# A change to a kernel

A Trainium2 kernel in Tile. Each change is traced through the code before it is run; then its result is given, and at the end why.

## The inputs

From the reference program:

~~~python
kernel_name = 'mk_xattn_seq_d2_seqx_r4_39c4d2'
~~~

The reference program's inputs, by name, type and shape:

~~~text
x: float32 [16, 128, 512]
ctx_2048: float32 [16, 128, 512]
L0_xattn_ln1_w: float32 [512]
L0_xattn_ln1_b: float32 [512]
L0_xattn_ln2_w: float32 [512]
L0_xattn_ln2_b: float32 [512]
L0_xattn_maa_x: float32 [512]
L0_xattn_maa_w1: float32 [512, 160]
L0_xattn_maa_w2: float32 [5, 32, 512]
L0_xattn_maa_stack: float32 [1, 5, 512]
L0_xattn_time_decay: float32 [512]
L0_xattn_td_w1: float32 [512, 64]
L0_xattn_td_w2: float32 [64, 512]
L0_xattn_u: float32 [32, 16, 1]
L0_xattn_Wr: float32 [512, 512]
L0_xattn_Wk: float32 [512, 512]
L0_xattn_Wv: float32 [512, 512]
L0_xattn_Wg: float32 [512, 512]
L0_xattn_Wo: float32 [512, 512]
L0_xattn_gn_w: float32 [512]
L0_xattn_gn_b: float32 [512]
L0_xattn_ffn_maa_k: float32 [512]
L0_xattn_ffn_maa_r: float32 [512]
L0_xattn_Wfk: float32 [512, 512]
L0_xattn_Wfr: float32 [512, 512]
L0_xattn_Wfv: float32 [512, 512]
L1_xattn_Wn: float32 [128, 128]
L1_xattn_bn: float32 [128]
L1_xattn_Wm: float32 [128, 128]
L1_xattn_bm: float32 [128]
L1_xattn_Wl: float32 [128, 128]
L1_xattn_bl: float32 [128]
L1_xattn_Wo: float32 [128, 128]
L1_xattn_bo: float32 [128]
~~~

## The kernel

This version passes the check below.

~~~python
from contextlib import ExitStack, nullcontext
import concourse.bass as bass
import concourse.tile as tile
from concourse import mybir
from concourse._compat import with_exitstack
FP = mybir.dt.float32
FPR = mybir.dt.float32r
I32 = mybir.dt.int32
AF = mybir.ActivationFunctionType
ALU = mybir.AluOpType
AX = mybir.AxisListType
B, L, E, H, S = 16, 128, 512, 32, 16
EPS = 1e-5
(V_LN1W, V_LN1B, V_MAAX, V_TD, V_U, V_GNW, V_GNB, V_LN2W, V_LN2B, V_FMK, V_FMR) = range(11)
NV = 11
n = 2
G = B // n
NT = n * L
PRO = (1, 2, 4, 8, 16)
LEV = (4, 8, 16)
WOFF = {2: 0, 4: 64, 8: 96, 16: 112, 32: 120}
OFF = [0, 1, 2, 3, 4, 4]
ORDER = [3, 4, 2, 1, 0, 5]
DLY = [-0.2, 0.2, 0.0, 0.4, 0.8, 0.4]
EARLY = {0: [0, 1], 1: [2, 3], 2: [4, 5, 6, 7]}
LASTX = 2
@with_exitstack
def rwkv_xattn_kernel(ctx: ExitStack, tc: tile.TileContext, a: dict, out: bass.AP):
    nc = tc.nc
    const = ctx.enter_context(tc.tile_pool(name="const", bufs=1))
    small = ctx.enter_context(tc.tile_pool(name="small", bufs=4))
    ps = ctx.enter_context(tc.tile_pool(name="ps", bufs=1, space=bass.MemoryType.PSUM))
    dr = ctx.enter_context(tc.tile_pool(name="dr", bufs=2, space=bass.MemoryType.DRAM))
    sb = ctx.enter_context(tc.tile_pool(name="sb", bufs=2))
    sb1 = ctx.enter_context(tc.tile_pool(name="sb1", bufs=1))
    xpool = ctx.enter_context(tc.tile_pool(name="xp", bufs=2))
    PSB = dict(bx=2, c=2, pt=1, lv=1, ls=1, la=1)
    def T(tag, g=None, last=None):
        if g == G - 1 and last:
            tag = last
        return dict(tag=tag, bufs=PSB[tag])
    def load(name, shape, dt=FP):
        t = const.tile(shape, dt, name=name)
        nc.sync.dma_start(out=t, in_=a[name])
        return t
    def loadx(g):
        x = xpool.tile([128, n, 512], FP, name="x")
        nc.sync.dma_start(out=x, in_=a["x"][n * g : n * g + n].rearrange("b t e -> t b e"))
        return [x[:, b] for b in range(n)]
    def loadxn(g):
        t = [sb.tile([128, 512], FP, name="xn") for _ in range(n)]
        for b in range(n):
            nc.sync.dma_start(out=t[b], in_=a["x"][n * g + b])
        return t
    x0 = loadxn(0)
    vec = load("vec", [128, NV, 4])
    ident = load("ident", [128, 128])
    st = load("st", [128, 2, 4, B])
    w1 = load("maa_w1", [128, 4, 160])
    LATE = dict(td_w1=[128, 4, 64], td_w2=[128, 512], l1w=[128, 4, 128], l1b=[128, 4], emat=[128, 32], bdm=[128, 8, 16],
                lvm=[128, 3, 16], dgm=[128, 32])
    late = {k: const.tile(v, I32 if k in ("lvm", "dgm") else FP, name=k) for k, v in LATE.items()}
    td1, td2, l1w, l1b, emat, bdm, lvm, dgm = late.values()
    WnT, WmT, Wl, WoT = (l1w[:, i, :] for i in range(4))
    wcT = const.tile([128, 128], FP, name="wcT")
    cb = const.tile([128, 1], FP, name="cb")
    def load_late():
        for k in late:
            nc.sync.dma_start(out=late[k], in_=a[k])
        nc.vector.tensor_scalar(vec[:, V_GNW : V_GNB + 1, :], vec[:, V_GNW : V_GNB + 1, :], 0.5, None, ALU.mult)
        pc = ps.tile([128, 512], FP, name="pc", **T("ls"))
        nc.tensor.matmul(pc[:, 0:128], lhsT=Wl, rhs=WoT, start=True, stop=True)
        nc.tensor.matmul(pc[:, 128:129], lhsT=WoT, rhs=l1b[:, 2:3], start=True, stop=True)
        nc.vector.tensor_copy(wcT, pc[:, 0:128])
        nc.vector.tensor_tensor(cb, pc[:, 128:129], l1b[:, 3:4], ALU.add)
    mhalf = const.tile([128, 1], FP, name="mhalf")
    nc.gpsimd.memset(mhalf, -0.5)
    halft = const.tile([128, 1], FP, name="halft")
    nc.gpsimd.memset(halft, 0.5)
    stk = [const.tile([98, 5, 256], FPR, name=f"sk{i}") for i in range(2)]
    KX = const.tile([128, 4 * n, 8, 64], FP, name="KX")
    VX = const.tile([128, 4, 4, 128], FP, name="VX")
    AM = const.tile([128, n, 32, 32], FP, name="AM")
    PP = const.tile([128, 4, 516], FP, name="PP")
    def clear():
        for sk in stk:
            nc.gpsimd.memset(sk[96:98].bitcast(FP), 1.0)
        nc.gpsimd.memset(PP.rearrange("p a f -> p (a f)"), 0.0)
        nc.gpsimd.memset(KX.rearrange("p a h s -> p (a h s)"), 0.0)
        nc.gpsimd.memset(VX.rearrange("p c q f -> p (c q f)"), 0.0)
        nc.gpsimd.memset(AM.rearrange("p b h s -> p (b h s)"), 0.0)
    D = {}
    def rownorm(dst, xap, tag, how, ssum=None):
        sm = lambda nm, w=1: small.tile([128, w], FP, name=nm, tag=tag + nm)
        rs, nb = sm("rs"), sm("nb")
        lin = lambda o, i, scale, bias: nc.vector.tensor_scalar(o, i, scale, bias, ALU.mult, ALU.add)
        if how == "dve":
            st6, mv = sm("st6", 6), sm("mv", 2)
            nc.vector.bn_stats(st6, xap)
            nc.vector.bn_aggr(mv, st6)
            lin(nb, mv[:, 0:1], -1.0, 0.0)
            lin(rs, mv[:, 1:2], 1.0, EPS)
        else:
            if ssum is None:
                ssum = sm("su")
                nc.scalar.activation(dst, xap, AF.Identity, accum_out=ssum)
            lin(nb, ssum, -1.0 / E, 0.0)
            sq = sm("sq")
            nc.scalar.activation(dst, xap, AF.Square, bias=nb, accum_out=sq)
            lin(rs, sq, 1.0 / E, EPS)
        D["pow"] = nc.gpsimd.tensor_tensor(rs, rs, mhalf[:, 0:1], ALU.pow).ins
        nc.vector.tensor_tensor(nb, nb, rs, ALU.mult)
        nc.scalar.activation(dst, xap, AF.Identity, bias=nb, scale=rs)
    def axpb(dst, x, vi, y):
        for cc in range(4):
            nc.vector.scalar_tensor_tensor(dst[:, cc], x[:, cc], vec[:, vi, cc : cc + 1], y[:, cc], ALU.mult, ALU.add)
    w2s = const.tile([98, 5, 512], FPR, name="w2s")
    def stack_w2():
        a2 = a["maa_w2"].rearrange("p f e -> p (f e)")
        ws = w2s.rearrange("p f e -> p (f e)")
        for i in range(3):
            c = slice(1024 * i, min(1024 * i + 1024, 2560))
            w2 = sb.tile([128, 1024], FP, name="w2", tag="wb")[:, 0 : c.stop - c.start]
            for r in range(3):
                nc.sync.dma_start(out=w2[32 * r : 32 * r + 32], in_=a2[:, c])
            nc.vector.tensor_copy(ws[0:96, c], w2[0:96])
            nc.vector.tensor_tensor(ws[32:64, c], w2[32:64], ws[32:64, c].bitcast(FP), ALU.subtract)
        ms = sb.tile([128, 1024], FP, name="ms", tag="wb")[0:5]
        nc.sync.dma_start(out=ms[:, 0:512], in_=a["maa_stack"].rearrange("p f e -> (p f) e"))
        msh = sb.tile([128, 512], FPR, name="msh", tag="wb")[0:5]
        nc.vector.tensor_copy(msh, ms[:, 0:512])
        msl = sb.tile([128, 512], FPR, name="msl", tag="wc")[0:5]
        nc.vector.tensor_tensor(msl, ms[:, 0:512], msh.bitcast(FP), ALU.subtract)
        msD = dr.tile([2, 5, 512], FP, name="msD", bufs=1)
        nc.sync.dma_start(out=msD[0], in_=msh.bitcast(FP))
        nc.sync.dma_start(out=msD[1], in_=msl.bitcast(FP))
        nc.sync.dma_start(out=w2s[96:98].bitcast(FP), in_=msD)
    wvc = dr.tile([2, 128, 2, 512], FP, name="wvc", bufs=1)
    def center_wv():
        for m2 in range(2):
            wvs = sb.tile([128, 2, 512], FP, name="wvs", tag="wb")
            nc.sync.dma_start(out=wvs, in_=a["Wv"][m2])
            wv = wvs.rearrange("p m (h j) -> p (m h) j", j=16)
            mj = small.tile([128, 64], FP, name="mj", bufs=1)
            nc.vector.tensor_reduce(mj, wv, AX.X, ALU.add)
            nc.vector.tensor_scalar(mj, mj, 1.0 / S, None, ALU.mult)
            nc.vector.tensor_tensor(wv, wv, mj[:, :, None].to_broadcast([128, 64, 16]), ALU.subtract)
            nc.sync.dma_start(out=wvc[m2], in_=wvs)
    JORD = [0, 3, 1, 2, 4]
    def norm_T(xs, sidx, vw, vb, g, xT, how, ssum):
        xn = []
        for b in range(n):
            t = xs[b] if how == "dve" else sb.tile([128, 512], FP, name="xn")
            rownorm(t, xs[b], "ln", how, ssum[b])
            xn.append(t)
        nc.gpsimd.tensor_copy(xT[:, :, :, 0], st[:, sidx, :, n * g : n * g + n])
        for c0 in range(0, 4, 2):
            pt = ps.tile([128, 2, n, 128], FP, name="pt", **T("pt"))
            for c in range(2):
                for b in range(n):
                    nc.tensor.transpose(pt[:, c, b], xn[b][:, 128 * (c0 + c) : 128 * (c0 + c) + 128], ident)
            for c in range(2):
                cc = c0 + c
                nc.scalar.activation(xT[:, cc, :, 1:129], pt[:, c], AF.Identity,
                                     bias=vec[:, vb, cc : cc + 1], scale=vec[:, vw, cc : cc + 1])
    def wpair(nm, m2):
        late = nm in ("Wo", "Wfk", "Wfr", "Wfv")
        t = sb.tile([128, 2, 512], FP, name="wb", tag="wc" if late else "wb", bufs=2)
        nc.sync.dma_start(out=t, in_=wvc[m2] if nm == "Wv" else a[nm][m2])
        return t
    def proj(nm, xm, m2):
        pj = ps.tile([128, 2, NT], FP, name="pj", **T("bx"))
        wb = wpair(nm, m2).rearrange("p m (c f) -> p m c f", c=4)
        for m in range(2):
            for cc in range(4):
                nc.tensor.matmul(pj[:, m], lhsT=wb[:, m, cc, :], rhs=xm[:, cc], start=cc == 0, stop=cc == 3)
        return pj.rearrange("p c (b t) -> p c b t", b=n)
    def stageB(g):
        D.setdefault(g, {})
        yield
        x = x0 if g == 0 else loadxn(g)
        xaT = sb.tile([128, 4, n, 129], FP, name="xaT")
        norm_T(x, 1, V_LN1W, V_LN1B, g, xaT, "dve", (None, None))
        yield
        sx = sb.tile([128, 4, n, 128], FP, name="sx")
        nc.vector.tensor_tensor(sx, xaT[:, :, :, 0:128], xaT[:, :, :, 1:129], ALU.subtract)
        xq = sb1.tile([128, 4, n, 128], FP, name="xq", tag="gt")
        axpb(xq, sx, V_MAAX, xaT[:, :, :, 1:129])
        if g == 0:
            with tc.issue_after(D["pow"]):
                clear()
            stack_w2()
            load_late()
        p1 = ps.tile([128, 2, NT], FP, name="p1", **T("bx"))
        for k, f in enumerate((128, 32)):
            for cc in range(4):
                nc.tensor.matmul(p1[0:f, k], lhsT=w1[:, cc, 128 * k : 128 * k + f], rhs=xq[:, cc], start=cc == 0,
                                 stop=cc == 3)
        hl = sb1.tile([128, 2, 2, NT], FPR, name="thhl", tag="gt")
        th = sb.tile([128, 2, NT], FP, name="th", tag="xn")
        for k, f in enumerate((128, 32)):
            nc.scalar.activation(th[0:f, k], p1[0:f, k], AF.Tanh)
            nc.scalar.copy(hl[0:f, 0, k], th[0:f, k])
            nc.vector.tensor_tensor(hl[0:f, 1, k], th[0:f, k], hl[0:f, 0, k].bitcast(FP), ALU.subtract)
        sk = stk[g % 2]
        for i, f in enumerate(JORD):
            src = slice(32 * (f % 4), 32 * (f % 4) + 32)
            nc.vector.tensor_copy(sk[0:32, f], hl[src, 0, f // 4])
            nc.scalar.copy(sk[32:64, f], hl[src, 0, f // 4])
            (nc.vector.tensor_copy if i % 2 else nc.scalar.copy)(sk[64:96, f], hl[src, 1, f // 4])
        D[g].update(xaT=xaT, sx=sx)
        if g == 0:
            center_wv()
        yield
    def stageB2(g):
        d = D[g]
        xaT, sx, sk = d["xaT"], d["sx"], stk[g % 2]
        mixed = {}
        def mix(j):
            t = mixed.pop(j) if j in mixed else mix_(j)
            i = JORD.index(j)
            if i < 4:
                mixed[JORD[i + 1]] = mix_(JORD[i + 1])
            return t
        def mix_(j):
            xm = sb.tile([128, 4, n, 128], FP, name="xm", tag="xm")
            for c2 in range(2):
                px = ps.tile([128, 2, NT], FP, name="px", **T("bx"))
                for c in range(2):
                    cc = 2 * c2 + c
                    nc.tensor.matmul(px[:, c], lhsT=w2s[:, j, 128 * cc : 128 * cc + 128], rhs=sk[:, j],
                                     start=True, stop=True)
                sl = slice(2 * c2, 2 * c2 + 2)
                nc.vector.tensor_tensor(xm[:, sl], px.rearrange("p c (b t) -> p c b t", b=n), sx[:, sl], ALU.mult)
                nc.vector.tensor_tensor(xm[:, sl], xm[:, sl], xaT[:, sl, :, 1:129], ALU.add)
            return xm
        def do_w():
            xm = mix(1)
            pd = ps.tile([128, L], FP, name="pd", **T("bx"))
            for cc in range(4):
                for b in range(n):
                    nc.tensor.matmul(pd[64 * b : 64 * b + 64], lhsT=td1[:, cc, :], rhs=xm[:, cc, b], start=cc == 0,
                                     stop=cc == 3)
            dt = sb1.tile([128, L], FP, name="dt")
            nc.scalar.activation(dt, pd, AF.Tanh)
            w = sb1.tile([128, 4, n, 128], FP, name="w")
            pw = [ps.tile([128, 4, L], FP, name="pw", **T("bx")) for _ in range(n)]
            for m in range(4):
                for b in range(n):
                    f = slice(64 * b, 64 * b + 64)
                    nc.tensor.matmul(pw[b][:, m], lhsT=td2[f, 128 * m : 128 * m + 128], rhs=dt[f], start=True, stop=True)
            for m in range(4):
                for b in range(n):
                    nc.scalar.activation(w[:, m, b], pw[b][:, m], AF.Exp, bias=vec[:, V_TD, m : m + 1])
            nc.scalar.activation(w, w, AF.Exp, scale=-1.0)
            d["w"] = w
        def chan(nm, j, name):
            xm = mix(j)
            t = sb.tile([128, 4, n, 128], FP, name=name)
            for m2 in range(2):
                nc.scalar.copy(t[:, 2 * m2 : 2 * m2 + 2], proj(nm, xm, m2))
            d[name] = t
        def do_v():
            xm = mix(2)
            wbs = [wpair("Wv", m2) for m2 in range(2)]
            vt = sb.tile([128, n, 512], FP, name="vt")
            for b in range(n):
                pv = ps.tile([128, 512], FP, name="pv", **T("bx"))
                for m in range(4):
                    nc.tensor.matmul(pv, lhsT=xm[:, m, b], rhs=wbs[m // 2][:, m % 2], start=m == 0, stop=m == 3)
                nc.scalar.copy(vt[:, b], pv)
            d["vt"] = vt
            vD = d["vD"] = dr.tile([128, n, 512], FP, name="vD")
            nc.sync.dma_start(out=vD, in_=vt)
        def do_g():
            xm = mix(4)
            gt = sb1.tile([128, 4, n, 128], FP, name="gt", tag="gt")
            for m2 in range(2):
                pj4 = proj("Wg", xm, m2)
                sl = slice(2 * m2, 2 * m2 + 2)
                nc.scalar.activation(gt[:, sl], pj4, AF.Tanh, scale=0.5)
                nc.vector.scalar_tensor_tensor(gt[:, sl], gt[:, sl], 1.0, pj4, ALU.add, ALU.mult)
            gD = dr.tile([128, 4, n, 128], FP, name="gD", bufs=4)
            d["last"] = nc.sync.dma_start(out=gD, in_=gt)
            d["gD"] = gD
        for j in JORD:
            (lambda: chan("Wk", 0, "k"), do_w, do_v, lambda: chan("Wr", 3, "r"), do_g)[j]()
            yield
    def stageR(g):
        d = D[g]
        k, r, w, vt = d["k"], d["r"], d["w"], d["vt"]
        wl = sb1.tile([128, 4 * n, 124], FP, name="wl")
        src = w.rearrange("p c b t -> p (c b) t")
        for m in PRO:
            v = src.rearrange("p a (k s) -> p a k s", s=2)
            dst = wl[:, :, WOFF[2 * m] : WOFF[2 * m] + 64 // m]
            nc.vector.tensor_tensor(dst, v[:, :, :, 0], v[:, :, :, 1], ALU.mult)
            src = dst
        kf, rf = (t.rearrange("p c b t -> p (c b) t") for t in (k, r))
        s0 = sb1.tile([128, n, 4, 16], FP, name="s0")
        nc.sync.dma_start(out=s0.rearrange("p b c j -> p (b c j)"), in_=a["s0"][g])
        sm = small.tile([128, n, 4], FP, name="sm")
        nc.vector.tensor_reduce(sm, s0, AX.X, ALU.add)
        nc.vector.tensor_scalar(sm, sm, 1.0 / S, None, ALU.mult)
        nc.vector.tensor_tensor(s0, s0, sm[:, :, :, None].to_broadcast([128, n, 4, 16]), ALU.subtract)
        dg = PP.rearrange("p a (s q) -> p a s q", s=4)
        four = lambda t, b, o, k: t[:, :, b].rearrange("p a (q s) -> p a s q", s=4)[:, :, o : o + k]
        ru = sb1.tile([128, 4, n, 128], FP, name="ru", tag="at")
        for cc in range(4):
            nc.scalar.activation(ru[:, cc], r[:, cc], AF.Identity, scale=vec[:, V_U, cc : cc + 1])
        def pairs(b):
            tt = lambda o, x, y: nc.vector.tensor_tensor(o, x, y, ALU.mult)
            tt(dg[:, :, :, 0:128:4], four(ru, b, 0, 4), four(k, b, 0, 4))
            tt(dg[:, :, 0:3, 1:129:4], four(r, b, 1, 3), four(k, b, 0, 3))
            kw = sb1.tile([128, 4, 2, 32], FP, name="kw")
            tt(kw, four(k, b, 0, 2), four(w, b, 1, 2))
            tt(dg[:, :, 0:2, 2:129:4], four(r, b, 2, 2), kw)
            tt(kw[:, :, 0], kw[:, :, 0], w[:, :, b, 2:128:4])
            tt(dg[:, :, 0, 3:129:4], r[:, :, b, 3:128:4], kw[:, :, 0])
            pq = ps.tile([128, 512], FP, name="pq", **T("lv"))
            for cc in range(4):
                nc.tensor.matmul(pq[32 * cc : 32 * cc + 32], lhsT=emat, rhs=PP[:, cc, 0:512], start=True, stop=True)
            pc = sb1.tile([128, 512], FP, name="pc4", tag="kt")
            nc.scalar.copy(pc, pq)
            p4 = ps.tile([128, 4, 4, 32], FP, name="p4", **T("pt"))
            for q in range(4):
                nc.tensor.transpose(p4[:, q].rearrange("p c h -> p (c h)"), pc[:, 128 * q : 128 * q + 128], ident)
            for cc in range(4):
                nc.vector.copy_predicated(
                    AM[:, b, 8 * cc : 8 * cc + 8].rearrange("p h (q s) -> p h q s", s=4),
                    dgm.rearrange("p (q s) -> p q s", s=4)[:, None].to_broadcast([128, 8, 8, 4]),
                    p4[:, :, cc, 0:8].rearrange("p s h -> p h s")[:, :, None].to_broadcast([128, 8, 8, 4]))
        def expand(li):
            m = LEV[li]
            ks = sb1.tile([128, 4 * n, 64], FP, name="ks", tag="sq")
            nc.scalar.copy(ks.rearrange("p a (q m) -> p a q m", m=m),
                           kf.rearrange("p a (q s m) -> p a q s m", s=2, m=m)[:, :, :, 0])
            for h in range(8):
                p = slice(16 * h, 16 * h + 16)
                nc.sync.dma_start(out=KX[p, :, h], in_=ks[p])
        def wblock(m, half):
            if m == 1:
                return w.rearrange("p c b (q s) -> p (c b) q s", s=2)[:, :, :, half : half + 1]
            v = wl[:, :, WOFF[m] : WOFF[m] + 128 // m].rearrange("p a (q s) -> p a q s", s=2)[:, :, :, half : half + 1]
            return v if m == 1 else v.to_broadcast([128, 4 * n, 64 // m, m])
        def decay(t, m, half):
            v = t.rearrange("p a (q s m) -> p a q s m", s=2, m=m)[:, :, :, half]
            nc.vector.tensor_tensor(v, v, wblock(m, 1 - half), ALU.mult)
        for b in range(n):
            pairs(b)
            yield
        decay(kf, 1, 0)
        decay(kf, 2, 0)
        expand(0)
        decay(kf, 4, 0)
        decay(rf, 1, 1)
        decay(rf, 2, 1)
        yield
        for li, m in enumerate(LEV):
            pl = []
            for b in range(n):
                t = ps.tile([128, 512], FP, name="pl", **T("lv"))
                for cc in range(4):
                    for c in range(4):
                        cs = slice(32 * c, 32 * c + 32)
                        nc.tensor.matmul(t[cs, 128 * cc : 128 * cc + 128], lhsT=r[:, cc, b, cs],
                                         rhs=KX[:, n * cc + b, :, 16 * c : 16 * c + 16], start=True, stop=True)
                nc.vector.copy_predicated(
                    AM[:, b].rearrange("p h (q s m) -> p h q s m", s=2, m=m)[:, :, :, 0],
                    lvm[:, li].rearrange("p (q m) -> p q m", m=m)[:, None].to_broadcast([128, 32, 16 // m, m]),
                    t.rearrange("p (h q m) -> p h q m", h=32, m=m))
                yield
            decay(rf, m, 1)
            if li < 2:
                expand(li + 1)
                decay(kf, 2 * m, 0)
            yield
        y = sb1.tile([128, n, 512], FP, name="y")
        var = small.tile([128, n, 32], FP, name="var", bufs=2)
        for b in range(n):
            for q in range(4):
                nc.sync.dma_start(out=VX[32 * q : 32 * q + 32, :, q],
                                  in_=d["vD"][:, b, 128 * q : 128 * q + 128].rearrange("(c s) f -> s c f", s=32))
            pk = ps.tile([128, 512], FP, name="pk", **T("pt"))
            for cc in range(4):
                nc.tensor.transpose(pk[:, 128 * cc : 128 * cc + 128], k[:, cc, b], ident)
            kt = sb1.tile([128, 512], FP, name="kt")
            nc.scalar.copy(kt, pk)
            Sx = sb1.tile([128, 4, 4, 8, 16], FP, name="Sx")
            Sc = s0[:, b, :, None, :].to_broadcast([128, 4, 4, 16])
            def spread(c, src):
                o = Sx[:, c].rearrange("p m (a q) j -> p m a (q j)", a=2)
                nc.vector.tensor_tensor(o, src, bdm.rearrange("p (a q) j -> p a (q j)", a=2)[:, None].to_broadcast([128, 4, 2, 64]), ALU.mult)
            nc.vector.tensor_tensor(Sx[:, 0], s0[:, b, :, None, :].to_broadcast([128, 4, 8, 16]),
                                    bdm[:, None].to_broadcast([128, 4, 8, 16]), ALU.mult)
            vb = vt[:, b].rearrange("p (q x j) -> p x q j", q=4, x=8)
            yield
            for c in range(3):
                cs = slice(32 * c, 32 * c + 32)
                pu = ps.tile([128, 4, 4, 16], FP, name="pu", **T("lv"))
                for cc in range(4):
                    for hf in range(2):
                        f = slice(64 * hf, 64 * hf + 64)
                        nc.tensor.matmul(pu[f, cc], lhsT=kt[cs, 128 * cc + 64 * hf : 128 * cc + 64 * hf + 64],
                                         rhs=vb[cs, 2 * cc + hf], start=True, stop=True)
                wc = wl.rearrange("p (c b) s -> p c b s", b=n)[:, :, b, WOFF[32] + c]
                Sn = sb.tile([128, 4, 4, 16], FP, name="Sn")
                nc.vector.tensor_tensor(Sn, Sc, wc[:, :, None, None].to_broadcast([128, 4, 4, 16]), ALU.mult)
                nc.vector.tensor_tensor(Sn, Sn, pu, ALU.add)
                spread(c + 1, Sn.rearrange("p m q j -> p m (q j)")[:, :, None].to_broadcast([128, 4, 2, 64]))
                Sc = Sn
                yield
            at = sb1.tile([128, 8, 128], FP, name="at")
            for x4 in range(2):
                pa = ps.tile([128, 4, 128], FP, name="pa", **T("pt"))
                for x in range(4):
                    nc.tensor.transpose(pa[:, x], AM[:, b, 4 * (4 * x4 + x) : 4 * (4 * x4 + x) + 4].rearrange("p h s -> p (h s)"), ident)
                nc.scalar.copy(at[:, 4 * x4 : 4 * x4 + 4], pa)
            yield
            po = ps.tile([128, 512], FP, name="po", **T("lv"))
            for cc in range(4):
                for c in range(4):
                    cs = slice(32 * c, 32 * c + 32)
                    nc.tensor.matmul(po[cs, 128 * cc : 128 * cc + 128], lhsT=r[:, cc, b, cs],
                                     rhs=Sx[:, c, cc].rearrange("p h j -> p (h j)"), start=True, stop=True)
                for x in (2 * cc, 2 * cc + 1):
                    for c in range(4):
                        cs = slice(32 * c, 32 * c + 32)
                        nc.tensor.matmul(po[cs, 64 * x : 64 * x + 64], lhsT=at[:, x, cs],
                                         rhs=VX[:, c, :, 16 * x : 16 * x + 16], start=False, stop=True,
                                         skip_group_check=True)
            yield
            nc.scalar.copy(y[:, b], po)
            sq = sb1.tile([128, 512], FP, name="sq")
            nc.scalar.activation(sq, y[:, b], AF.Square)
            nc.vector.tensor_reduce(var[:, b], sq.rearrange("p (h j) -> p h j", j=16), AX.X, ALU.add)
            yield
        v, t, rs = (small.tile([128, n, 32], FP, name=q, bufs=2) for q in ("gv", "gt", "gr"))
        nc.vector.tensor_scalar(v, var, 1.0 / S, EPS, ALU.mult, ALU.add)
        nc.vector.tensor_scalar(t.bitcast(I32), v.bitcast(I32), 1, None, ALU.logical_shift_right)
        nc.vector.tensor_scalar(rs.bitcast(I32), t.bitcast(I32), -1, 0x5F3759DF, ALU.mult, ALU.add)
        for _ in range(4):
            nc.vector.tensor_tensor(t, rs, rs, ALU.mult)
            nc.vector.scalar_tensor_tensor(t, t, -0.5, v, ALU.mult, ALU.mult)
            nc.vector.scalar_tensor_tensor(rs, t, 1.5, rs, ALU.add, ALU.mult)
        y4 = y.rearrange("p b (h j) -> p (b h) j", j=16)
        nc.vector.tensor_tensor(y4, y4, rs.rearrange("p b h -> p (b h)")[:, :, None].to_broadcast([128, n * 32, 16]), ALU.mult)
        d["y"] = y
        yield
    def behind(g):
        return tc.issue_after(D[g]["last"].ins) if g < G else nullcontext()
    def stageC(g):
        d = D[g]
        with behind(g + 1):
            x = d["x"] = loadx(g)
            wo = [wpair("Wo", m2) for m2 in range(2)]
        d["ssum"] = [None, None]
        yT = sb1.tile([128, 4, n, 128], FP, name="yT")
        gt = sb1.tile([128, 4, n, 128], FP, name="gt2", tag="xk2")
        nc.sync.dma_start(out=gt, in_=d["gD"])
        for b in range(n):
            pt = ps.tile([128, 4, 128], FP, name="py", **T("pt"))
            for m in range(4):
                nc.tensor.transpose(pt[:, m], d["y"][:, b, 128 * m : 128 * m + 128], ident)
            for m in range(4):
                nc.scalar.activation(yT[:, m, b], pt[:, m], AF.Identity, bias=vec[:, V_GNB, m : m + 1],
                                     scale=vec[:, V_GNW, m : m + 1])
        nc.vector.tensor_tensor(yT, yT, gt, ALU.mult)
        xcT = sb1.tile([128, 4, n, 129], FP, name="xcT")
        sx2 = sb1.tile([128, 4, n, 128], FP, name="sx2")
        xk2 = sb1.tile([128, 4, n, 128], FP, name="xk2")
        def tokmajor(wname, act, use, wbs=None):
            wbs = wbs or [wpair(wname, m2) for m2 in range(2)]
            for b in range(n):
                pt = ps.tile([128, 512], FP, name="ptk", **T("c"))
                for m in range(4):
                    nc.tensor.matmul(pt, lhsT=act[:, m, b], rhs=wbs[m // 2][:, m % 2], start=m == 0, stop=m == 3)
                use(b, pt)
        def add(b, y, nm):
            su = small.tile([128, 1], FP, name=nm)
            nc.vector.scalar_tensor_tensor(x[b], y, 1.0, x[b], ALU.mult, ALU.add, accum_out=su)
            return su
        ssum = [None, None]
        def use_o(b, p):
            ssum[b] = add(b, p, "su2")
        tokmajor("Wo", yT, use_o, wo)
        yield
        norm_T(x, 0, V_LN2W, V_LN2B, g, xcT, "act", ssum)
        xc = xcT[:, :, :, 1:129]
        nc.vector.tensor_tensor(sx2, xcT[:, :, :, 0:128], xc, ALU.subtract)
        axpb(xk2, sx2, V_FMK, xc)
        axpb(sx2, sx2, V_FMR, xc)
        yield
        kk = sb1.tile([128, 4, n, 128], FP, name="kk", tag="yT")
        for m2 in range(2):
            pj = ps.tile([128, 2, NT], FP, name="pj", **T("c"))
            wb = wpair("Wfk", m2).rearrange("p m (c f) -> p m c f", c=4)
            for m in range(2):
                for cc in range(4):
                    nc.tensor.matmul(pj[:, m], lhsT=wb[:, m, cc, :], rhs=xk2[:, cc], start=cc == 0, stop=cc == 3)
            q = kk[:, 2 * m2 : 2 * m2 + 2]
            nc.scalar.activation(q, pj.rearrange("p c (b t) -> p c b t", b=n), AF.Relu)
            nc.scalar.activation(q, q, AF.Square)
        yield
        def use_r(b, p):
            t = sx2[:, :, b]
            nc.scalar.activation(t, p.rearrange("p (c t) -> p c t", c=4), AF.Tanh, scale=0.5)
            nc.scalar.activation(t, t, AF.Identity, scale=0.5, bias=halft)
        tokmajor("Wfr", sx2, use_r)
        yield
        def use_f(b, p):
            r = sx2[:, :, b]
            nc.vector.tensor_tensor(r, r, p.rearrange("p (c t) -> p c t", c=4), ALU.mult)
            xv = x[b].rearrange("p (c t) -> p c t", c=4)
            su = small.tile([128, 1], FP, name="su3")
            nc.vector.scalar_tensor_tensor(xv, r, 1.0, xv, ALU.mult, ALU.add, accum_out=su)
            d["ssum"][b] = su
        tokmajor("Wfv", kk, use_f)
        yield
    def inorm(xap, tag, how, ssum=None, tile_=dict(tag="l1n", bufs=1)):
        xn = sb.tile([128, 512], FP, name="l1n", **tile_)
        rownorm(xn, xap, tag, how, ssum)
        return xn
    def context(g, b):
        i = b % 2
        xs = sb1.tile([128, 512], FP, name="xs", tag=("yT", "xk2")[i])
        nc.sync.dma_start(out=xs, in_=a["ctx"][n * g + b])
        xsn = inorm(xs, "xs", "dve", None, dict(tag="e", bufs=2))
        mv = sb1.tile([128, 1024], FP, name="MVe", tag=("xcT", "sx2")[i])
        pm = ps.tile([128, 512], FP, name="pm", **T("ls"))
        nc.tensor.matmul(pm, lhsT=WmT, rhs=xsn, start=True, stop=True)
        nc.scalar.activation(mv[:, 0:512], pm, AF.Identity, bias=l1b[:, 1:2])
        pV = ps.tile([128, 512], FP, name="pV", **T("la"))
        for sc in range(4):
            sl = slice(128 * sc, 128 * sc + 128)
            nc.tensor.matmul(pV[:, sl], lhsT=xs[:, sl], rhs=wcT, start=True, stop=True)
        nc.scalar.copy(mv[:, 512:1024], pV)
        mvD = dr.tile([128, 1024], FP, name="mvD", bufs=16)
        nc.sync.dma_start(out=mvD, in_=mv)
        D.setdefault(g, {}).setdefault("mvD", []).append(mvD)
    def stageE(gs):
        for g in gs:
            for b in range(n):
                context(g, b)
                yield
    def stageX(g):
        d = D[g]
        d["MV"] = []
        for b in range(n):
            if g == G - 1:
                mv = sb.tile([128, 1024], FP, name="MVl", tag="xm")
            else:
                mv = sb.tile([128, 1024], FP, name="MV")
            with behind(g + 2):
                nc.sync.dma_start(out=mv, in_=d["mvD"][b])
            d["MV"].append(mv)
            yield
    def stageLb(g, b):
        d = D[g]
        xb = d["x"][b]
        mv = d["MV"][b]
        Mm, Vc = mv[:, 0:512], mv[:, 512:1024].rearrange("p (c t) -> p c t", c=4)
        xh = inorm(xb, "xh", "act", d["ssum"][b])
        pn = ps.tile([128, 512], FP, name="pn", **T("ls", g, ("pt", "bx")[b]))
        nc.tensor.matmul(pn, lhsT=WnT, rhs=xh, start=True, stop=True)
        Mn = sb.tile([128, 512], FP, name="Mn")
        nc.scalar.activation(Mn, pn, AF.Identity, bias=l1b[:, 0:1])
        for tt in range(4):
            tsl = slice(128 * tt, 128 * tt + 128)
            pS = ps.tile([128, 512], FP, name="pS", **T("ls", g, ("c", "lv")[b]))
            nc.tensor.matmul(pS, lhsT=Mn[:, tsl], rhs=Mm, start=True, stop=True)
            nm = small.tile([128, 3], FP, name="nm")
            nc.vector.tensor_reduce(nm[:, 0:1], pS, AX.X, ALU.max, negate=True)
            e = sb.tile([128, 512], FP, name="e")
            nc.scalar.activation(e, pS, AF.Exp, bias=nm[:, 0:1], accum_out=nm[:, 1:2])
            nc.vector.reciprocal(nm[:, 2:3], nm[:, 1:2])
            nc.scalar.activation(e, e, AF.Identity, scale=nm[:, 2:3])
            pA = ps.tile([128, 4, 128], FP, name="pA", **T("la", g, ("ls", "la")[b]))
            for sc in range(4):
                nc.tensor.transpose(pA[:, sc], e[:, 128 * sc : 128 * sc + 128], ident)
            AT = sb1.tile([128, 4, 128], FP, name="AT")
            nc.scalar.copy(AT, pA)
            pO = ps.tile([128, 128], FP, name="pO", **T("la", g, ("pt", "bx")[b]))
            for sc in range(4):
                nc.tensor.matmul(pO, lhsT=Vc[:, sc], rhs=AT[:, sc], start=sc == 0, stop=sc == 3)
            nc.vector.scalar_tensor_tensor(xb[:, tsl], pO, cb, xb[:, tsl], ALU.add, ALU.add)
            yield
        nc.sync.dma_start(out=out[n * g + b], in_=xb)
        yield
    def stageL(g):
        gens = [stageLb(g, b) for b in range(n)]
        while gens:
            for q in list(gens):
                try:
                    next(q)
                except StopIteration:
                    gens.remove(q)
            yield
    def interleave(streams):
        live = [[0, cnt, gen, dl, key] for gen, cnt, dl, key in streams]
        while live:
            live.sort(key=lambda s: s[3] + s[0] / s[1])
            s = next(s for s in live if all((q, s[4][1]) in done for q in NEED[s[4][0]]))
            try:
                next(s[2])
                s[0] += 1
            except StopIteration:
                live.remove(s)
                done.add(s[4])
    ST = [(stageB, 3), (stageB2, 5), (stageR, 30), (stageC, 5), (stageL, 6), (stageX, 2)]
    NEED = [(), (0,), (1,), (2,), (3, 5), (), ()]
    done = set()
    def step_of(k, g):
        if k == 5 and g == G - 1:
            return g + LASTX
        return g + OFF[k]
    for step in range(G + max(OFF)):
        streams = []
        for k in ORDER:
            for g in range(G):
                if step_of(k, g) == step:
                    streams.append((ST[k][0](g), ST[k][1], DLY[k], (k, g)))
        if step in EARLY:
            gs = EARLY[step]
            streams.append((stageE(gs), 2 * len(gs), 1, (6, step)))
        interleave(streams)
def _prep(np, inp):
    f = lambda nm: np.asarray(inp[nm])
    def rows(w):
        return w.reshape(4, 128, -1).transpose(1, 0, 2)
    def pairs(w):
        return w.reshape(2, 2, 128, 512).transpose(0, 2, 1, 3)
    def blocks(w):
        return pairs(w.reshape(4, 128, 4, 128).transpose(2, 1, 0, 3).reshape(4, 128, 512))
    L0 = lambda nm: f("L0_xattn_" + nm)
    L1 = lambda nm: f("L1_xattn_" + nm)
    r = {}
    r["x"] = f("x")
    ctx = f("ctx_2048")
    r["ctx"] = ctx
    for nm in ("Wk", "Wr", "Wg", "Wfk"):
        r[nm] = blocks(L0(nm).T)
    r["Wv"] = pairs(L0("Wv").T.reshape(512, 8, 4, 16).transpose(0, 2, 1, 3).reshape(512, 512))
    for nm in ("Wo", "Wfr", "Wfv"):
        r[nm] = pairs(L0(nm).T)
    r["maa_w1"] = rows(L0("maa_w1"))
    r["td_w1"] = rows(L0("td_w1"))
    r["td_w2"] = np.concatenate([L0("td_w2")] * 2)
    r["maa_w2"] = L0("maa_w2").transpose(1, 0, 2)
    r["maa_stack"] = L0("maa_stack").reshape(1, 5, 512)
    vs = [L0("ln1_w"), L0("ln1_b"), L0("maa_x"), L0("time_decay"), L0("u").reshape(512), L0("gn_w"),
          L0("gn_b"), L0("ln2_w"), L0("ln2_b"), L0("ffn_maa_k"), L0("ffn_maa_r")]
    r["vec"] = np.stack(vs).reshape(NV, 4, 128).transpose(2, 0, 1)
    r["st"] = ctx[:, 0:2].reshape(B, 2, 4, 128).transpose(3, 1, 2, 0)
    s0 = ctx[:, 2:18].reshape(G, n, 4, 8, 16, 16)
    r["s0"] = s0.transpose(0, 3, 4, 1, 2, 5).reshape(G, 128, n * 64)
    r["l1w"] = np.stack([L1("Wn").T, L1("Wm").T, L1("Wl"), L1("Wo").T], axis=1)
    r["l1b"] = np.stack([L1("bn"), L1("bm"), L1("bl"), L1("bo")], axis=1)
    r["ident"] = np.eye(128, dtype=np.float32)
    p = np.arange(128)
    r["emat"] = (p[:, None] // 16 == np.arange(32)).astype(np.float32)
    r["bdm"] = np.repeat(r["emat"][:, 0:8, None], 16, 2)
    t = p % 32
    q = np.arange(16)
    lv = []
    for m in LEV:
        s = q // m * 2 * m + q % m
        lv.append((t[:, None] // (2 * m) == s // (2 * m)) & (t[:, None] % (2 * m) >= m))
    r["lvm"] = np.stack(lv, 1).astype(np.int32)
    r["dgm"] = (t[:, None] // 4 == np.arange(32) // 4).astype(np.int32)
    return {k: np.ascontiguousarray(v) for k, v in r.items()}
def kernel(**inputs):
    import numpy as _np
    import concourse.bacc as _bacc
    import concourse.tile as _tile
    from concourse import mybir as _mybir
    from concourse.bass_utils import run_bass_kernel_spmd as _run
    nc = _bacc.Bacc("TRN2", target_bir_lowering=False, num_devices=1, dynamic_dma_scratch_size=1024)
    arrays, args = {}, {}
    for name, v in _prep(_np, inputs).items():
        arrays[f"in_{name}_dram"] = v
        args[name] = nc.dram_tensor(f"in_{name}_dram", v.shape, _mybir.dt.from_np(v.dtype), kind="ExternalInput").ap()
    o = nc.dram_tensor("out_0_dram", (B, L, E), FP, kind="ExternalOutput").ap()
    with _tile.TileContext(nc, schedule_with_timeline_sim=True) as tc:
        rwkv_xattn_kernel(tc, args, o)
    r = _run(nc, [arrays], core_ids=[0])
    return r.results[0]["out_0_dram"]
~~~

## The check

Each version is built for the chip and then run in the instruction-level simulator with its race detector on. The run must end, and the outputs must be finite and agree with the reference within bounds. A version can fail by a data race, a semaphore race, a deadlock, NaN or inf, wrong values, a read of memory that it has not written, or a refusal by the build. The simulator fills memory that was never written with NaN and refuses most reads of bytes that still belong to an earlier tile. Tile gives a tile its slot at its first write; tiles of one tag take their slots in the order in which the code first writes them, while other ready work may be reordered; a deadlock over slots is found when the kernel is built. The race detector takes semaphore waits and drains, with what follows from them, as order. Queue order serves between TensorE's matmuls and transposes, except in the row-tile case below; on another engine it does not order a compute instruction's write after an earlier compute instruction's read, whatever the distance. It also counts as data races, when nothing orders them, two engines on one PSUM bank and 32-partition quadrant, reads included; two matmuls from different row tiles of one tiling mode into one bank and quadrant; and two Pool instructions in which different Q7 cores both read or both write the same 16 partitions, the cores being counted from each operand's start partition. A wait on an engine's compute instruction covers its earlier compute instructions. Most reads of SBUF or PSUM bytes last written under another tensor's name are refused, padding included.

## Change 1, to the kernel above

~~~diff
--- before.py
+++ after.py
@@ -34,7 +34,7 @@
     sb = ctx.enter_context(tc.tile_pool(name="sb", bufs=2))
     sb1 = ctx.enter_context(tc.tile_pool(name="sb1", bufs=1))
     xpool = ctx.enter_context(tc.tile_pool(name="xp", bufs=2))
-    PSB = dict(bx=2, c=2, pt=1, lv=1, ls=1, la=1)
+    PSB = dict(bx=2, c=2, lv=2, ls=1, la=1)
     def T(tag, g=None, last=None):
         if g == G - 1 and last:
             tag = last
@@ -155,7 +155,7 @@
             xn.append(t)
         nc.gpsimd.tensor_copy(xT[:, :, :, 0], st[:, sidx, :, n * g : n * g + n])
         for c0 in range(0, 4, 2):
-            pt = ps.tile([128, 2, n, 128], FP, name="pt", **T("pt"))
+            pt = ps.tile([128, 2, n, 128], FP, name="pt", **T("c"))
             for c in range(2):
                 for b in range(n):
                     nc.tensor.transpose(pt[:, c, b], xn[b][:, 128 * (c0 + c) : 128 * (c0 + c) + 128], ident)
@@ -191,23 +191,27 @@
                 clear()
             stack_w2()
             load_late()
-        p1 = ps.tile([128, 2, NT], FP, name="p1", **T("bx"))
-        for k, f in enumerate((128, 32)):
-            for cc in range(4):
-                nc.tensor.matmul(p1[0:f, k], lhsT=w1[:, cc, 128 * k : 128 * k + f], rhs=xq[:, cc], start=cc == 0,
-                                 stop=cc == 3)
+        p1 = ps.tile([128, 2, NT], FP, name="p1", **T("c"))
+        for cc in range(4):
+            nc.tensor.matmul(p1[:, 0], lhsT=w1[:, cc, 0:128], rhs=xq[:, cc], start=cc == 0, stop=cc == 3)
+        for cc in range(4):
+            for q in range(4):
+                nc.tensor.matmul(p1[32 * q : 32 * q + 32, 1, 0:64], lhsT=w1[:, cc, 128:160],
+                                 rhs=xq[:, cc, q // 2, 64 * (q % 2) : 64 * (q % 2) + 64], start=cc == 0, stop=cc == 3)
         hl = sb1.tile([128, 2, 2, NT], FPR, name="thhl", tag="gt")
         th = sb.tile([128, 2, NT], FP, name="th", tag="xn")
-        for k, f in enumerate((128, 32)):
-            nc.scalar.activation(th[0:f, k], p1[0:f, k], AF.Tanh)
-            nc.scalar.copy(hl[0:f, 0, k], th[0:f, k])
-            nc.vector.tensor_tensor(hl[0:f, 1, k], th[0:f, k], hl[0:f, 0, k].bitcast(FP), ALU.subtract)
+        for k, f in enumerate((NT, 64)):
+            nc.scalar.activation(th[:, k, 0:f], p1[:, k, 0:f], AF.Tanh)
+            nc.scalar.copy(hl[:, 0, k, 0:f], th[:, k, 0:f])
+            nc.vector.tensor_tensor(hl[:, 1, k, 0:f], th[:, k, 0:f], hl[:, 0, k, 0:f].bitcast(FP), ALU.subtract)
         sk = stk[g % 2]
-        for i, f in enumerate(JORD):
-            src = slice(32 * (f % 4), 32 * (f % 4) + 32)
-            nc.vector.tensor_copy(sk[0:32, f], hl[src, 0, f // 4])
-            nc.scalar.copy(sk[32:64, f], hl[src, 0, f // 4])
-            (nc.vector.tensor_copy if i % 2 else nc.scalar.copy)(sk[64:96, f], hl[src, 1, f // 4])
+        for i, j in enumerate(JORD):
+            for q in range(4 if j == 4 else 1):
+                src, c = (slice(32 * q, 32 * q + 32), slice(64 * q, 64 * q + 64)) if j == 4 else (slice(32 * j, 32 * j + 32), slice(0, NT))
+                o = slice(0, c.stop - c.start)
+                nc.vector.tensor_copy(sk[0:32, j, c], hl[src, 0, j // 4, o])
+                nc.scalar.copy(sk[32:64, j, c], hl[src, 0, j // 4, o])
+                (nc.vector.tensor_copy if (i + q) % 2 else nc.scalar.copy)(sk[64:96, j, c], hl[src, 1, j // 4, o])
         D[g].update(xaT=xaT, sx=sx)
         if g == 0:
             center_wv()
@@ -322,7 +326,7 @@
                 nc.tensor.matmul(pq[32 * cc : 32 * cc + 32], lhsT=emat, rhs=PP[:, cc, 0:512], start=True, stop=True)
             pc = sb1.tile([128, 512], FP, name="pc4", tag="kt")
             nc.scalar.copy(pc, pq)
-            p4 = ps.tile([128, 4, 4, 32], FP, name="p4", **T("pt"))
+            p4 = ps.tile([128, 4, 4, 32], FP, name="p4", **T("lv"))
             for q in range(4):
                 nc.tensor.transpose(p4[:, q].rearrange("p c h -> p (c h)"), pc[:, 128 * q : 128 * q + 128], ident)
             for cc in range(4):
@@ -360,16 +364,18 @@
             pl = []
             for b in range(n):
                 t = ps.tile([128, 512], FP, name="pl", **T("lv"))
+                pl.append(t)
                 for cc in range(4):
                     for c in range(4):
                         cs = slice(32 * c, 32 * c + 32)
                         nc.tensor.matmul(t[cs, 128 * cc : 128 * cc + 128], lhsT=r[:, cc, b, cs],
                                          rhs=KX[:, n * cc + b, :, 16 * c : 16 * c + 16], start=True, stop=True)
+            yield
+            for b in range(n):
                 nc.vector.copy_predicated(
                     AM[:, b].rearrange("p h (q s m) -> p h q s m", s=2, m=m)[:, :, :, 0],
                     lvm[:, li].rearrange("p (q m) -> p q m", m=m)[:, None].to_broadcast([128, 32, 16 // m, m]),
-                    t.rearrange("p (h q m) -> p h q m", h=32, m=m))
-                yield
+                    pl[b].rearrange("p (h q m) -> p h q m", h=32, m=m))
             decay(rf, m, 1)
             if li < 2:
                 expand(li + 1)
@@ -381,7 +387,7 @@
             for q in range(4):
                 nc.sync.dma_start(out=VX[32 * q : 32 * q + 32, :, q],
                                   in_=d["vD"][:, b, 128 * q : 128 * q + 128].rearrange("(c s) f -> s c f", s=32))
-            pk = ps.tile([128, 512], FP, name="pk", **T("pt"))
+            pk = ps.tile([128, 512], FP, name="pk", **T("lv"))
             for cc in range(4):
                 nc.tensor.transpose(pk[:, 128 * cc : 128 * cc + 128], k[:, cc, b], ident)
             kt = sb1.tile([128, 512], FP, name="kt")
@@ -395,24 +401,27 @@
                                     bdm[:, None].to_broadcast([128, 4, 8, 16]), ALU.mult)
             vb = vt[:, b].rearrange("p (q x j) -> p x q j", q=4, x=8)
             yield
+            pu2 = [ps.tile([128, 2, 4, 4, 16], FP, name="pu", **T("lv")) for _ in range(2)]
+            pu = [pu2[0][:, 0], pu2[0][:, 1], pu2[1][:, 0]]
+            for cc in range(4):
+                for hf in range(2):
+                    f = slice(64 * hf, 64 * hf + 64)
+                    for c in range(3):
+                        cs = slice(32 * c, 32 * c + 32)
+                        nc.tensor.matmul(pu[c][f, cc], lhsT=kt[cs, 128 * cc + 64 * hf : 128 * cc + 64 * hf + 64],
+                                         rhs=vb[cs, 2 * cc + hf], start=True, stop=True)
+            yield
             for c in range(3):
-                cs = slice(32 * c, 32 * c + 32)
-                pu = ps.tile([128, 4, 4, 16], FP, name="pu", **T("lv"))
-                for cc in range(4):
-                    for hf in range(2):
-                        f = slice(64 * hf, 64 * hf + 64)
-                        nc.tensor.matmul(pu[f, cc], lhsT=kt[cs, 128 * cc + 64 * hf : 128 * cc + 64 * hf + 64],
-                                         rhs=vb[cs, 2 * cc + hf], start=True, stop=True)
                 wc = wl.rearrange("p (c b) s -> p c b s", b=n)[:, :, b, WOFF[32] + c]
                 Sn = sb.tile([128, 4, 4, 16], FP, name="Sn")
                 nc.vector.tensor_tensor(Sn, Sc, wc[:, :, None, None].to_broadcast([128, 4, 4, 16]), ALU.mult)
-                nc.vector.tensor_tensor(Sn, Sn, pu, ALU.add)
+                nc.vector.tensor_tensor(Sn, Sn, pu[c], ALU.add)
                 spread(c + 1, Sn.rearrange("p m q j -> p m (q j)")[:, :, None].to_broadcast([128, 4, 2, 64]))
                 Sc = Sn
                 yield
             at = sb1.tile([128, 8, 128], FP, name="at")
             for x4 in range(2):
-                pa = ps.tile([128, 4, 128], FP, name="pa", **T("pt"))
+                pa = ps.tile([128, 4, 128], FP, name="pa", **T("lv"))
                 for x in range(4):
                     nc.tensor.transpose(pa[:, x], AM[:, b, 4 * (4 * x4 + x) : 4 * (4 * x4 + x) + 4].rearrange("p h s -> p (h s)"), ident)
                 nc.scalar.copy(at[:, 4 * x4 : 4 * x4 + 4], pa)
@@ -459,7 +468,7 @@
         gt = sb1.tile([128, 4, n, 128], FP, name="gt2", tag="xk2")
         nc.sync.dma_start(out=gt, in_=d["gD"])
         for b in range(n):
-            pt = ps.tile([128, 4, 128], FP, name="py", **T("pt"))
+            pt = ps.tile([128, 4, 128], FP, name="py", **T("c"))
             for m in range(4):
                 nc.tensor.transpose(pt[:, m], d["y"][:, b, 128 * m : 128 * m + 128], ident)
             for m in range(4):
@@ -561,7 +570,7 @@
         mv = d["MV"][b]
         Mm, Vc = mv[:, 0:512], mv[:, 512:1024].rearrange("p (c t) -> p c t", c=4)
         xh = inorm(xb, "xh", "act", d["ssum"][b])
-        pn = ps.tile([128, 512], FP, name="pn", **T("ls", g, ("pt", "bx")[b]))
+        pn = ps.tile([128, 512], FP, name="pn", **T("ls", g, ("lv", "bx")[b]))
         nc.tensor.matmul(pn, lhsT=WnT, rhs=xh, start=True, stop=True)
         Mn = sb.tile([128, 512], FP, name="Mn")
         nc.scalar.activation(Mn, pn, AF.Identity, bias=l1b[:, 0:1])
@@ -580,7 +589,7 @@
                 nc.tensor.transpose(pA[:, sc], e[:, 128 * sc : 128 * sc + 128], ident)
             AT = sb1.tile([128, 4, 128], FP, name="AT")
             nc.scalar.copy(AT, pA)
-            pO = ps.tile([128, 128], FP, name="pO", **T("la", g, ("pt", "bx")[b]))
+            pO = ps.tile([128, 128], FP, name="pO", **T("la", g, ("lv", "bx")[b]))
             for sc in range(4):
                 nc.tensor.matmul(pO, lhsT=Vc[:, sc], rhs=AT[:, sc], start=sc == 0, stop=sc == 3)
             nc.vector.scalar_tensor_tensor(xb[:, tsl], pO, cb, xb[:, tsl], ALU.add, ALU.add)
~~~

### Trace

1. The hunks in order.
- `PSB`: tag `pt` is removed and `lv` goes from 1 to 2 slots.
- `norm_T`: `pt` moves to tag `c`.
- `stageB`: `p1` moves to `c`. The 32-wide group becomes four column tiles `p1[32q:32q+32, 1, 0:64]`. The `th`/`hl` extents and the `sk` copies are reshaped.
- `pairs`: `p4` moves to `lv`.
- LEV loop: both `pl` tiles are written, then a yield, then both are read.
- `pk` moves to `lv`.
- `pu`: two tiles `[128,2,4,4,16]`, three views, all matmuls issued first with `c` innermost.
- `pa` moves to `lv`, and `py` moves to `c`.
- `stageLb`: for the last group with b=0, `pn` and `pO` move to `lv`.

2. PSUM space. bx 2 + c 2 + lv 2 + ls 1 + la 1 = 8 banks, and PSUM has 8. `pu2` holds 2·4·4·16 = 512 fp32 = 2048 B per partition, which is one bank. `p1` is 2·256·4 = 2048 B. No remaining `T("pt")` call is left unchanged: the diff covers `norm_T`, `p4`, `pk`, `pa`, `py`, `pn` and `pO`. The banks fit exactly.

3. `p1` accumulation. Group k=0 covers all 128 partitions and columns 0..255 over cc=0..3, and is complete before k=1 begins. The k=1 trips run as follows.
- cc=0, q=0: partitions 0..31, columns 256..319, `start=True`. This clears the written-bits of quadrant 0 of the bank but not the data.
- cc=0, q=1..3: the same in quadrants 1..3.
- cc=1..3: `start=False`, adding onto set bits.

Do the four open groups clear each other's bits? The Trainium skill, page "PSUM — Partial Sum Buffer", states that groups in different quadrants of one bank are independent. Each q owns one quadrant. `lhsT` and `rhs` start at partition 0 with K=128, so these are column tiles of a single row tile. The k=0 data survives.

4. `th`, `hl`, `sk`. k=0 reads `p1[:,0,0:256]` and k=1 reads `p1[:,1,0:64]`, all written in step 3. Quadrant q holds tokens `b=q//2`, `64*(q%2)..+64`, which are flat tokens 64q..64q+63.
- j=4: q=0 copies `hl[0:32,·,1,0:64]` to `sk[·,4,0:64]`. q=2 copies `hl[64:96]` to columns 128..191. q=3 copies `hl[96:128]` to columns 192..255. The token order matches.
- j<4: `src=32j..32j+32`, `j//4=0`, columns 0..255, as before.

`hl[:,·,1,64:256]` is never written and never read, since `o` stops at 64. In the subtract, both SBUF inputs start at partition 0.

5. Tag `c` slots. It now carries `pt`, `p1`, `py`, `ptk`, `pj` and the last group's `pS` for b=0. Each tile is written and read inside one yield segment: `ptk` is read by `use(b, pt)`, `pt` by the activations, `p1` by the Tanh. Readers are therefore traced before later writers of the tag, and no cycle over slots arises here.

6. Tag `lv` in `pairs`, LEV, `pk` and `pa`.
- `pq` is read by `nc.scalar.copy(pc, pq)` and `p4` takes the other slot.
- In LEV, `pl[0]` and `pl[1]` hold both slots across the yield. Could another stream ask for `lv` there? Outside `stageR` only `stageLb` for g=7 uses it. That runs at step 7+4=11, and `stageR(7)` runs at step 9.
- The `copy_predicated` reads follow the yield, and `decay(rf, m, 1)` and `expand(li + 1)` still come after both sets of matmuls.
- `pk` is released by `nc.scalar.copy(kt, pk)`, which does not depend on any `pu` write. `pu2[1]` can therefore take that slot.
- `pa` waits for `pu2`, whose reads are traced earlier.

The slots turn over.

7. The `pu` views. `pu[0] = pu2[0][:, 0]` is columns 0..255 of one bank. `pu[1] = pu2[0][:, 1]` is columns 256..511 of the same bank. `pu[2] = pu2[1][:, 0]` lies in the other bank. The operands are `kt[cs, …]` and `vb[cs, …]` with `cs = slice(32c, 32c+32)`, so K=32 and the row tile is 32c. M=64 and the output is on partitions `f`. The trips:
- cc=0, hf=0, c=0: row tile 0, bank A, partitions 0..63, columns 0..63.
- cc=0, hf=0, c=1: row tile 32, bank A, partitions 0..63, columns 256..319.
- cc=0, hf=0, c=2: row tile 64, bank B.
- cc=2, hf=1: c=0 then c=1, both bank A, partitions 64..127, columns 128..191 and 384..447.
- cc=3, hf=1: the same pair, columns 192..255 and 448..511.

All 24 matmuls have the same 32×64 tile shape.

8. Does anything order c=0 against c=1? The Trainium skill, page "PSUM — Partial Sum Buffer", states that different row tiles cannot access one bank at the same time and that software must synchronise them. It also records that two such writes into one bank and quadrant raise the collision error.

The page "TensorE: Matmul & The Clock Gate" states that matmuls start and end in program order, but those in distinct row groups run concurrently. Program order therefore does not separate them.

The two matmuls write disjoint columns and share no data dependency. No instruction of another engine lies between them. In the old code each c had its own `pu` tile on the one `lv` slot. The write for c+1 waited for the release after `tensor_tensor(Sn, Sn, pu, ALU.add)`, which itself waited on the matmuls of c. That wait went with the removed block. The check exempts row tiles from queue order and counts this pair as a data race. The pair occurs at g=0, b=0, cc=0, hf=0 on quadrants 0 and 1, on every schedule.

9. `pu` values and reads. Every matmul has `start=True, stop=True`, so clearing bits harms nothing. `pu[c]` is covered for cc 0..3 and both halves. `pu2[1][:, 1]` is neither written nor read. VectorE takes one PSUM input. Apart from the conflict, the sums match the old ones.

10. `stageLb`, g=7. `lv` carries `pn` and `pO` for b=0 and `pS` for b=1. Each is consumed in its own segment: `pn` by the `Mn` activation, `pO` by the `scalar_tensor_tensor`, and `pS` by the reduce and the Exp. Two slots suffice.

11. Weighing. Space, slot order, accumulation bits and index maps close in steps 2 to 6, 9 and 10, so the build is expected to go through and the earlier stages to run clean. The one open fault is in steps 7 and 8: back-to-back matmuls from row tiles 0 and 32 write the bank of `pu2[0]` on the same quadrants with only queue order between them. The forecast is a data race, a PSUM bank conflict, first met in `stageR(0)`.

Verdict before the run: it fails with a data race (chance of passing: 4 in 100).

### Result

The version failed with a data race.

~~~text
PsumBankConflict: PSUM bank conflict (core 0): PE WRITE(pu_1078) and the earlier PE WRITE(pu_1078) both use PSUM bank 7, partitions 0-31, and nothing orders them: the earlier instruction is PE instruction #361 and engine PE is only synchronized with PE instructions through #357. PSUM collision: two Tensor Engine matmuls from different row tiles (stationary operands at SBUF partitions 0 and 32, tiling mode 32x64) write the same PSUM bank quadrant (partitions 0-63 and 0-63) without ordering. The PE array runs different row tiles of one tiling mode concurrently; on trn2 this is NRT error 1004 (PSUM_COLLISION) at 4 or more fp32 columns per matmul and silently wrong sums at 1-2 columns.
Prior Instruction I-1080 :  PE Matmult wait:S[Activation_49]>=110 out=[dt.float32@pu_1078_set:[[512, 64], [1, 64]]] in=[dt.float32@vt_615_set:[[1024, 32], [128, 4], [1, 16]], dt.float32@kt_1074_set:[[512, 32], [1, 64]]] start_tensor_calc=True stop_tensor_calc=True tile_size=(32, 64) tile_position=(0, 0) 
Current Instruction I-1081 :  PE Matmult out=[dt.float32@pu_1078_set+256:[[512, 64], [1, 64]]] in=[dt.float32@vt_615_set+32768:[[1024, 32], [128, 4], [1, 16]], dt.float32@kt_1074_set+16384:[[512, 32], [1, 64]]] start_tensor_calc=True stop_tensor_calc=True tile_size=(32, 64) tile_position=(32, 0) 
~~~

## Why change 1 failed

Another version passed the same check. Against the failing version:

~~~diff
--- before.py
+++ after.py
@@ -401,21 +401,25 @@
                                     bdm[:, None].to_broadcast([128, 4, 8, 16]), ALU.mult)
             vb = vt[:, b].rearrange("p (q x j) -> p x q j", q=4, x=8)
             yield
-            pu2 = [ps.tile([128, 2, 4, 4, 16], FP, name="pu", **T("lv")) for _ in range(2)]
-            pu = [pu2[0][:, 0], pu2[0][:, 1], pu2[1][:, 0]]
-            for cc in range(4):
-                for hf in range(2):
-                    f = slice(64 * hf, 64 * hf + 64)
-                    for c in range(3):
-                        cs = slice(32 * c, 32 * c + 32)
-                        nc.tensor.matmul(pu[c][f, cc], lhsT=kt[cs, 128 * cc + 64 * hf : 128 * cc + 64 * hf + 64],
-                                         rhs=vb[cs, 2 * cc + hf], start=True, stop=True)
+            pu = [ps.tile([128, 4, 4, 16], FP, name="pu", **T("lv")) for _ in range(2)]
+            def gains(cs_):
+                for cc in range(4):
+                    for hf in range(2):
+                        f = slice(64 * hf, 64 * hf + 64)
+                        for c in cs_:
+                            cs = slice(32 * c, 32 * c + 32)
+                            nc.tensor.matmul(pu[c][f, cc], lhsT=kt[cs, 128 * cc + 64 * hf : 128 * cc + 64 * hf + 64],
+                                             rhs=vb[cs, 2 * cc + hf], start=True, stop=True)
+            gains((0, 1))
             yield
             for c in range(3):
                 wc = wl.rearrange("p (c b) s -> p c b s", b=n)[:, :, b, WOFF[32] + c]
                 Sn = sb.tile([128, 4, 4, 16], FP, name="Sn")
                 nc.vector.tensor_tensor(Sn, Sc, wc[:, :, None, None].to_broadcast([128, 4, 4, 16]), ALU.mult)
                 nc.vector.tensor_tensor(Sn, Sn, pu[c], ALU.add)
+                if c == 0:
+                    pu.append(ps.tile([128, 4, 4, 16], FP, name="pu", **T("lv")))
+                    gains((2,))
                 spread(c + 1, Sn.rearrange("p m q j -> p m (q j)")[:, :, None].to_broadcast([128, 4, 2, 64]))
                 Sc = Sn
                 yield
~~~

The fault is in `pu = [pu2[0][:, 0], pu2[0][:, 1], pu2[1][:, 0]]` with `for c in range(3)` innermost. `pu[0]` and `pu[1]` are the two 1024 B halves of one 2 KiB bank. The message names the first pair. I-1080 has `tile_position=(0, 0)` and writes `pu_1078`. I-1081 has `tile_position=(32, 0)`, writes `pu_1078_set+256` (4·4·16 = 256 fp32) and carries no wait. Both write partitions 0-63 of bank 7.

The deciding rule is in the Trainium skill, page "PSUM — Partial Sum Buffer": different row tiles may not use one bank at once, and software must order them. The message agrees.

The matmul line also stood in the original kernel, with `pu[f, cc]` as its output. There each `c` had its own `pu` on the single `lv` slot, so c+1 waited for the VectorE read of c.

The repair is a cure. `pu = [ps.tile(...) for _ in range(2)]` gives c=0 and c=1 separate banks under `gains((0, 1))`. The third tile is first written by `gains((2,))`, after `tensor_tensor(Sn, Sn, pu[c], ALU.add)` for c=0. It needs a freed slot, so it waits on that slot's reader.

A chip would be harmed: these matmuls write 64 columns, and the page records error 1004 from 4 columns upward.

The trace in hindsight. Steps 7 and 8 decided it. They placed `pu[0]` and `pu[1]` in one bank, at columns 0..63 and 256..319, from row tiles 0 and 32, with only queue order between them. The message confirms the tiling mode 32x64, the offset +256, partitions 0-63 and the missing wait on I-1081. The run settles that the build accepted the 8 banks of step 2 and found no slot cycle (steps 5, 6, 10). The passing version keeps the `p1`, `hl`, `sk` and `pl` lines, so steps 3, 4 and 6 (apart from its lines on `pu2`, which that version replaces) hold in the simulator; on a chip this was not run. No second fault was named.

To carry over. When matmuls with K=32 operand slices from different start partitions are issued back to back, check the PSUM bank and quadrant each one writes; disjoint columns of one tile still collide. Where a per-iteration tile is merged into a shared one, list the slot wait that disappears.
